# A change to a kernel

A Trainium2 kernel in raw Bass. Each change is traced through the code before it is run; then its result is given, and at the end why.

## The inputs

From the reference program:

~~~python
kernel_name = 'mk_gnn_ffn_d1_gnn_r16_8f972c'
~~~

The reference program's inputs, by name, type and shape:

~~~text
x: float32 [1250, 256]
src: int32 [40000]
dst: int32 [40000]
L0_gnn_W_l: float32 [256, 256]
L0_gnn_W_r: float32 [256, 256]
L0_gnn_att: float32 [4, 64]
L0_gnn_bias: float32 [256]
L0_gnn_gamma: float32 [256]
L0_gnn_beta: float32 [256]
L0_ffn_Wr: float32 [256, 64]
L0_ffn_br: float32 [64]
L0_ffn_W1: float32 [64, 256, 512]
L0_ffn_b1: float32 [64, 512]
L0_ffn_W2: float32 [64, 512, 256]
L0_ffn_b2: float32 [64, 256]
~~~

## The kernel

This version passes the check below. Parts that the changes do not touch are left out, as marked.

~~~python
from contextlib import ExitStack
import numpy as np
import concourse.bass as bass
from concourse import mybir
ALU = mybir.AluOpType
ACT = mybir.ActivationFunctionType
AX_X = mybir.AxisListType.X
F32 = mybir.dt.float32
BF16 = mybir.dt.bfloat16
I32 = mybir.dt.int32
P = 128
N, D = 1250, 256
E = 40000
HEADS, HD = 4, 64
HX = HD + 2
DX = HEADS * HX
NW = -(-N // P)
NREM = N - (NW - 1) * P
NPAD = NW * P
TILES = -(-E // P)
U = 3
# ... lines 22 to 28 stand in the diff
STEPS = NI // U
ROWS = TILES + 1
# ... lines 31 to 37 stand in the diff
NE, HID, TOPK = 64, 512, 2
KC, HC = D // P, HID // P
CAP = 96
RING = 16
RG, GS, AHEAD = 20, 8, 3
LAG = 14
RM, RT, RL, RA = LAG + 2, 3, 3, 3
XR, YR = RING // 2, RING // 4
# ... lines 46 to 49 left out
        self.eng, self.sem, self.n = eng, sem, 0
# ... lines 51 to 54 left out
    def then(self, ins):
        self(ins)
        self.eng.wait_ge(self.sem, self.n)
def col(ap, *sizes):
    shape = list(ap.shape)
# ... lines 60 to 63 left out
def load_weights(eng, W1, W2, w1, w2, w_in, q, e):
    eng.dma_start(w1[q][:, :, :], W1[bass.ds(e, 1), :, :].rearrange("e (p c) n -> (e p) c n", c=KC)).then_inc(w_in[q], 16)
    eng.dma_start(w2[q][:, :, :], W2[bass.ds(e, 1), :, :].rearrange("e (p m) n -> (e p) m n", m=HC)).then_inc(w_in[q], 16)
def clear(eng, of, zslot, zout, lo, n):
    eng.dma_start(of.rearrange("(b s) f -> s b f", s=CAP)[:, bass.ds(lo, n), :],
                  zslot[:, :].unsqueeze(1).broadcast_to([CAP, n, D])).then_inc(zout, 16)
def load_rel(eng, rel_d, relb, rel_in, b):
    eng.dma_start(relb[:, :], rel_d[b * B:(b + 1) * B, :].rearrange("(o u) e -> o (u e)", o=1)
                  .broadcast_to([P, B * P])).then_inc(rel_in, 16)
def gather_group(nc, G, xl_tab, srcI, gathered, g):
    for u in range(U):
        nc.gpsimd.indirect_dma_start(out=G[:, g % RG, u * DX:(u + 1) * DX], out_offset=None, in_=xl_tab,
                                     in_offset=bass.IndirectOffsetOnAxis(ap=srcI[:, g * U + u:g * U + u + 1], axis=0)
                                     ).then_inc(gathered[g % GS], 16)
def load_windows(pe, regs, wrow, s):
    pe.load(regs, wrow[0:1, s, 0:U])
    return [pe.snap(x, min_val=0, max_val=NW - 1) for x in regs]
def gnn_moe(nc, x, src, dst, Wl, Wr, att, bias, gamma, beta, Rw, Rb, W1, b1, W2, b2, out):
    with ExitStack() as ctx:
        def sb(name, shape, dt=F32):
            return ctx.enter_context(nc.sbuf_tensor(name, shape, dt))
        def dram(name, shape, dt=F32):
            return nc.dram_tensor(name, shape, dt, kind="Internal").ap()
        def sem(name):
            return ctx.enter_context(nc.semaphore(name))
        srcp = dram("srcp", [ROWS, P], I32)
# ... lines 90 to 98 stand in the diff
        prow = sb("prow", [P, 1])
        iota32 = sb("iota32", [P, P])
        xs = sb("xs", [P, NW, D])
        xn = sb("xn", [P, NW, D])
        bg = sb("bg", [P, 3, D])
# ... lines 104 to 107 left out
        with ExitStack() as graph:
            def gsb(name, shape, dt=F32):
                return graph.enter_context(nc.sbuf_tensor(name, shape, dt))
            wrow = gsb("wrow", [1, STEPS, WPAD], I32)
            xr3 = gsb("xr3", [P, NW * 3 * DX], BF16)
            attb = gsb("attb", [P, DX])
            identb = gsb("identb", [P, P], BF16)
            srcI = gsb("srcI", [P, NI], I32)
            G = gsb("G", [P, RG, U * DX])
            gathered = [sem(f"gathered{r}") for r in range(GS)]
            zslot = gsb("zslot", [CAP, D])
# ... lines 119 to 125 stand in the diff
            graph_phase(nc, locals())
        for q in range(RING):
            w1.append(ctx.enter_context(nc.sbuf_tensor(f"w1_{q}", [P, KC, HID], F32)))
            w2.append(ctx.enter_context(nc.sbuf_tensor(f"w2_{q}", [P, HC, D], F32)))
        h_in = sb("h_in", [P, NW, D])
# ... lines 131 to 136 left out
        sums.close()
        expert_phase(nc, locals())
        overflow_phase(nc, locals())
# ... lines 140 to 148 stand in the diff
        def sem(name):
            return ctx.enter_context(nc.semaphore(name))
        iotai = sb("iotai", [P, NI], I32)
        Wlr = sb("Wlr", [P, KC, 2, DX])
# ... lines 153 to 156 left out
        before = sb("before", [P, CH, NI])
# ... lines 158 to 172 left out
        xlr = sb("xlr", [P, NW, 2, DX])
        Watt = sb("Watt", [P, KC * 2, HEADS])
        watp = sb("watp", [P, KC, 2 * D])
        rem = sb("rem", [P, NW, DX])
# ... lines 177 to 183 stand in the diff
        dstF = sb("dstF", [CI, CH, P])
        clampd = sb("clampd", [CI, CH, P])
        relm = sb("relm", [CI, CH, P])
        rel16 = sb("rel16", [CI, CH, P], BF16)
        psT = ctx.enter_context(nc.psum_tensor("psT", [P, 2, 512], F32))
# ... lines 189 to 191 left out
        psE = psT
        x_in, w_in, c_in, pad_set, tables, last_in, items_in, xl_out = map(sem, (
            "x_in", "w_in", "c_in", "pad_set", "tables", "last_in", "items_in", "xl_out"))
        consts, dv, rooted, normed, xT_ps, xT_sb, proj, xlr_sb, before_set, t_ps, t_set, rel_set, rel_ps = map(
# ... lines 196 to 198 left out
        gd_set, srcI_set, tab_set, ends_out, endr_set = map(sem, ("gd_set", "srcI_set", "tab_set", "ends_out", "endr_set"))
# ... lines 200 to 208 left out
        def _(sp):
            sp.wait_ge(zeroed, 1)
            sp.dma_start(xs[:, 0:NW - 1, :], x[0:(NW - 1) * P, :].rearrange("(w p) f -> p w f", p=P)).then_inc(x_in, 16)
            sp.dma_start(xs[0:NREM, NW - 1, :], x[(NW - 1) * P:N, :]).then_inc(x_in, 16)
            for j, W in enumerate((Wl, Wr)):
                for c in range(KC):
                    sp.dma_start(by_head(Wlr[:, c, j, :])[:, :, 0:HD],
                                 W[c * P:(c + 1) * P, :].rearrange("p (h d) -> p h d", d=HD)).then_inc(w_in, 16)
            sp.wait_ge(rel16_set, 1)
            sp.dma_start(rel_d.rearrange("(c k) e -> k c e", c=CH), rel16[:, :, :]).then_inc(rel_out, 16)
            sp.wait_ge(xlr_sb, NW // 2)
            sp.dma_start(xl_tab.rearrange("(w p) f -> p w f", p=P), xlr[:, :, 0, :]).then_inc(xl_out, 16)
            sp.wait_ge(gd_set, 1)
            for k, e in enumerate((0, P - 1)):
                sp.dma_start(ends_d[k, k:k + NI].rearrange("(c p) -> p c", c=CH), gd[:, :, e],
                             allow_slow_non_contiguous=True).then_inc(ends_out, 16)
# ... lines 225 to 238 stand in the diff
                flat = tab.rearrange("t e -> (t e)")
                act.dma_start(flat[0:E].rearrange("(a b) -> a b", a=16), a.rearrange("(a b) -> a b", a=16)).then_inc(tables, 16)
                act.wait_ge(pad_set, 2)
# ... lines 242 to 244 left out
            for c in range(CH):
                n = min(P, TILES - c * P)
                act.dma_start(lastd[0:n, c:c + 1], dstp[c * P:c * P + n, P - 1:P],
                              allow_slow_non_contiguous=True).then_inc(last_in, 16)
            act.wait_ge(zeroed, 3)
            act.dma_start(by_head(attb[:, :])[:, :, 0:HD], att.unsqueeze(0).broadcast_to([P, HEADS, HD])).then_inc(c_in, 16)
            for i, a in enumerate((bias, gamma, beta)):
                act.dma_start(bg[:, i, :], a.unsqueeze(0).broadcast_to([P, D])).then_inc(c_in, 16)
# ... lines 253 to 258 left out
            for j in range(2):
                for i in range(NW // 2):
                    n = j * (NW // 2) + i
                    act.wait_ge(proj, n + 1)
                    nc.scalar.copy(xlr[:, 2 * i:2 * i + 2, j, :], psX[:, n % 2, :, 0:DX]).then_inc(xlr_sb, 1)
                    if j == 1:
                        act.wait_ge(xlr_sb, n + 1)
                        nc.scalar.copy(xr3_part(i, 0), xlr[:, 2 * i:2 * i + 2, 1, :]).then_inc(xr_hi, 1)
            act.wait_ge(c_in, 64)
        @block.gpsimd
        def _(g):
            nc.gpsimd.memset(ident[:, :], 0.0).then_inc(consts, 1)
# ... lines 271 to 275 left out
            nc.gpsimd.iota(iotai[:, :], pattern=[[1, NI]], base=0, channel_multiplier=0).then_inc(iotas, 1)
# ... lines 277 to 291 left out
        def _(pe):
# ... lines 293 to 332 left out
        def _(dve):
# ... lines 334 to 364 left out
            for w in range(NW):
                nc.vector.tensor_scalar(xn[:, w, :], xs[:, w, :], mv[:, w, 0:1], rstd[:, w:w + 1],
                                        ALU.subtract, ALU.mult).then_inc(normed, 1)
# ... lines 368 to 372 left out
            nc.vector.tensor_scalar(tcol_i[:, :], psJ[0:CI, 0:CH], float(ROWS - 1), None, ALU.min).then_inc(t_set, 1)
# ... lines 374 to 379 left out
            dve.wait_ge(dv, c.n)
# ... lines 381 to 391 left out
            dve.wait_ge(dv, c.n)
# ... lines 393 to 399 left out
            for j in range(CH):
                last = nc.vector.tensor_scalar(gd[:, j, :], clampd[:, j, :], wcol[:, j:j + 1], None, ALU.add)
                c(last) if j < CH - 1 else last.then_inc(gd_set, 1)
            dve.wait_ge(rel_ps, 1)
            nc.vector.tensor_copy(srcI[:, 0:NI], psE[:, 0, 0:NI]).then_inc(srcI_set, 1)
# ... lines 405 to 419 stand in the diff
                dve.wait_ge(xr_hi, i + 1)
                c.then(V.tensor_tensor(rem[:, 2 * i:2 * i + 2, :], xr, part[0], ALU.subtract))
                c.then(V.tensor_copy(part[1], rem[:, 2 * i:2 * i + 2, :]))
# ... lines 423 to 431 stand in the diff
            return ctx.enter_context(nc.sbuf_tensor(name, shape, dt))
        def sem(name):
            return ctx.enter_context(nc.semaphore(name))
        MT = [sb(f"MT{r}", [P, U * P], BF16) for r in range(RT)]
# ... lines 436 to 494 stand in the diff
            sp.wait_ge(zset, 1)
            n = 0
            for b in range(NB):
                for of, lo, m in ((xs_d, 0, NE + OVB), (ys_d, NE, OVB)):
                    first, last = lo + b * m // NB, lo + (b + 1) * m // NB
# ... lines 500 to 502 left out
                if b + 2 < NB:
                    sp.wait_ge(onehot, GPB * (b + 1))
                    load_rel(sp, rel_d, relb[b % 2], rel_in[b % 2], b + 2)
                    sp.wait_ge(alpha, b + 1)
                    load_tabs(sp, b + 2)
            sp.wait_ge(zout, 16 * n)
        @block.gpsimd
        def _(g):
# ... lines 511 to 516 stand in the diff
            nc.gpsimd.tensor_tensor(xs[:, :, :], xs[:, :, :], bg[:, 2, :].unsqueeze(1).broadcast_to([P, NW, D]), ALU.add
                                    ).then_inc(folded, 1)
            nc.gpsimd.tensor_scalar(xn[:, :, :], xn[:, :, :], -1.0, None, ALU.add).then_inc(folded, 1)
# ... lines 520 to 591 stand in the diff
                        if (k, u) == (2, 2):
                            turn_ends(b, 1)
# ... lines 594 to 597 left out
                    if s >= LAG:
                        aggregate(s - LAG, u, old[u])
# ... lines 600 to 634 stand in the diff
            c = Chain(dve, dv)
            def build_onehot(s):
                b, k = s // GPB, s % GPB
                if k == 0:
# ... lines 639 to 649 stand in the diff
                V.tensor_tensor(every, every, attb[:, :].unsqueeze(1).broadcast_to([P, U, DX]), ALU.mult).then_inc(att_mul, 1)
            def score(s):
                b, k = s // GPB, s % GPB
# ... lines 653 to 758 stand in the diff
                if 0 <= s - LAG + 1 < STEPS:
                    weight(s - LAG + 1)
# ... lines 761 to 773 stand in the diff
def route_phase(nc, v):
    (ident, prow, iota32, Rw, Rb, b1, xs_d, h_in, gates, slot, nov, ovx, b1T) = (v[k] for k in (
        "ident prow iota32 Rw Rb b1 xs_d h_in gates slot nov ovx b1T").split())
    (bg, xs, xn, agg, W1, W2, w1, w2, w_in) = (v[k] for k in "bg xs xn agg W1 W2 w1 w2 w_in".split())
# ... lines 778 to 781 left out
    with ExitStack() as ctx:
        def sb(name, shape, dt=F32):
            return ctx.enter_context(nc.sbuf_tensor(name, shape, dt))
        def sem(name):
            return ctx.enter_context(nc.semaphore(name))
# ... lines 787 to 820 left out
        psT = ctx.enter_context(nc.psum_tensor("psTr", [P, 2, 512], F32))
# ... lines 822 to 824 left out
        rw_in, dv, consts = sem("rw_in"), sem("dv_route"), sem("consts_r")
# ... lines 826 to 830 left out
        lg_ps, picked, ranked, shifted, expd, slots, moved, ov_set, ov_ps = map(
# ... lines 832 to 834 left out
        def _(sp):
# ... lines 836 to 842 left out
        def _(act):
# ... lines 844 to 860 left out
        def _(g):
            G = nc.gpsimd
# ... lines 863 to 881 left out
        def _(pe):
            pe.wait_ge(rw_in, 48)
            for j, ws in enumerate(GROUPS):
# ... lines 885 to 891 left out
                for w in ws:
                    pe.wait_ge(hT_sb, w + 1)
                    to = psL[:, j, (w - ws[0]) * NE:(w - ws[0] + 1) * NE]
# ... lines 895 to 914 left out
        def _(dve):
# ... lines 916 to 961 left out
            for j, ws in enumerate(GROUPS):
# ... lines 963 to 977 left out
                last = V.tensor_tensor(both[:, lo:hi, :], pick[:, 0, lo:hi, :], pick[:, 1, lo:hi, :], ALU.add)
# ... lines 979 to 996 left out
            for bank, lo, hi in PARTS:
                n, at = hi - lo, (lo - bank * B1W) * NE
# ... lines 999 to 1018 left out
def expert_phase(nc, v):
    (ident, W1, W2, b2, xs_d, ys_d, b1T) = (v[k] for k in "ident W1 W2 b2 xs_d ys_d b1T".split())
    w1, w2, w_in = (v[k] for k in "w1 w2 w_in".split())
    with ExitStack() as ctx:
        def sb(name, shape, dt=F32):
            return ctx.enter_context(nc.sbuf_tensor(name, shape, dt))
        def sem(name):
            return ctx.enter_context(nc.semaphore(name))
        b2e = [sb(f"b2e_{r}", [CAP, D]) for r in range(XR)]
        X = [sb(f"X{r}", [CAP, D]) for r in range(XR)]
# ... lines 1029 to 1034 left out
        psT = ctx.enter_context(nc.psum_tensor("psHT", [P, 2, 512], F32))
# ... lines 1036 to 1053 left out
        def _(sp):
# ... lines 1055 to 1070 left out
        def _(g):
# ... lines 1072 to 1080 left out
        def _(pe):
# ... lines 1082 to 1091 left out
            def first(grp, r):
# ... lines 1093 to 1132 left out
        def _(dve):
# ... lines 1134 to 1158 left out
        def _(act):
# ... lines 1160 to 1183 left out
def overflow_phase(nc, v):
    (ident, W1, W2, b2, xs_d, ys_d, b1T, nov, ovx) = (v[k] for k in "ident W1 W2 b2 xs_d ys_d b1T nov ovx".split())
    with ExitStack() as ctx:
        def sb(name, shape, dt=F32):
            return ctx.enter_context(nc.sbuf_tensor(name, shape, dt))
        def sem(name):
            return ctx.enter_context(nc.semaphore(name))
# ... lines 1191 to 1193 left out
        X = sb("oX", [CAP, D])
# ... lines 1195 to 1204 left out
        def _(sp):
# ... lines 1206 to 1219 left out
        def _(pe):
# ... lines 1221 to 1239 left out
        def _(dve):
# ... lines 1241 to 1255 left out
def combine_phase(nc, v):
    out, xs, ys_d, slot, gates, fetched = (v[k] for k in "out xs ys_d slot gates fetched".split())
    with ExitStack() as ctx:
        def sem(name):
            return ctx.enter_context(nc.semaphore(name))
# ... lines 1261 to 1264 left out
        def _(g):
# ... lines 1266 to 1272 left out
        def _(dve):
# ... lines 1274 to 1282 left out
        def _(sp):
# ... lines 1284 to 1303 left out
~~~

## The check

Each version is built for the chip and then run in the instruction-level simulator with its race detector on. The run must end, and the outputs must be finite and agree with the reference within bounds. A version can fail by a data race, a semaphore race, a deadlock, NaN or inf, wrong values, a read of memory that it has not written, or a refusal by the build. The simulator fills memory that was never written with NaN and refuses most reads of bytes that still belong to an earlier tile. The race detector takes semaphore waits and drains, with what follows from them, as order. Queue order serves between TensorE's matmuls and transposes, except in the row-tile case below; on another engine it does not order a compute instruction's write after an earlier compute instruction's read, whatever the distance. It also counts as data races, when nothing orders them, two engines on one PSUM bank and 32-partition quadrant, reads included; two matmuls from different row tiles of one tiling mode into one bank and quadrant; and two Pool instructions in which different Q7 cores both read or both write the same 16 partitions, the cores being counted from each operand's start partition. A wait on an engine's compute instruction covers its earlier compute instructions. Most reads of SBUF or PSUM bytes last written under another tensor's name are refused, padding included.

## Change 1, to the kernel above

~~~diff
--- before.py
+++ after.py
@@ -22,7 +22,8 @@
 B = 27
 NI = -(-(TILES + NW - 1) // B) * B
 NB, GPB = NI // B, B // U
-RB = HEADS * (B + 1)
+BJ = B + 1
+RB = HEADS * BJ
 CH = 3
 CI = NI // CH
 assert B % U == 0 and NI % CH == 0 and CI <= P and RB <= P
@@ -31,7 +32,10 @@
 EPAD = ROWS * P - E
 BIG = 1e30
 WPAD = 4
-TAB = P + 1
+T_MASK, T_PEN, T_GO = 0, P, 2 * P + 1
+T_END = [3 * P + 2 + k * P for k in range(4)]
+TAB = T_END[-1] + P
+MG = 6
 SLOPE = 0.2
 LN_EPS = 1e-5
 SM_EPS = 1e-16
@@ -90,9 +94,9 @@
         dstp = dram("dstp", [ROWS, P], I32)
         xl_tab = dram("xl_tab", [NPAD, DX])
         rel_d = dram("rel_d", [NI, P], BF16)
-        tab_d = dram("tab_d", [NI, 3 * TAB])
+        tab_d = dram("tab_d", [NB, BJ, TAB])
         ends_d = dram("ends_d", [2, NI + 1])
-        thr_d = dram("thr_d", [NB, 4, B + 1])
+        thr_d = dram("thr_d", [NB, 4, BJ])
         xs_d = dram("xs_d", [SLOTS, D])
         ys_d = dram("ys_d", [SLOTS, D])
         ident = sb("ident", [P, P])
@@ -119,7 +123,7 @@
             zset, zout = sem("zslot_set"), sem("zslot_out")
             relb = [gsb(f"relb{b}", [P, B * P], BF16) for b in range(2)]
             rel_in = [sem(f"rel_in{b}") for b in range(2)]
-            endr = gsb("endr", [1, 2, NI + 1])
+            marks = G[0:1, RG - MG:RG, :].rearrange("o g f -> o (g f)")
             ends_in, tab_out = sem("ends_in"), sem("tab_out")
             node_phase(nc, locals())
             agg = sums.enter_context(nc.psum_tensor("agg", [P, NW * D], F32))
@@ -140,9 +144,9 @@
         combine_phase(nc, locals())
 def node_phase(nc, v):
     (x, src, dst, Wl, Wr, att, bias, gamma, beta, srcp, dstp, xl_tab, rel_d, tab_d, ends_d, ident, identb, prow, iota32,
-     xs, xn, xr3, attb, bg, srcI, wrow, G, gathered, relb, rel_in, endr, ends_in, tab_out, zslot, zset) = (v[k] for k in (
+     xs, xn, xr3, attb, bg, srcI, wrow, G, gathered, relb, rel_in, marks, ends_in, tab_out, zslot, zset) = (v[k] for k in (
          "x src dst Wl Wr att bias gamma beta srcp dstp xl_tab rel_d tab_d ends_d ident identb prow iota32 "
-         "xs xn xr3 attb bg srcI wrow G gathered relb rel_in endr ends_in tab_out zslot zset").split())
+         "xs xn xr3 attb bg srcI wrow G gathered relb rel_in marks ends_in tab_out zslot zset").split())
     with ExitStack() as ctx:
         def sb(name, shape, dt=F32):
             return ctx.enter_context(nc.sbuf_tensor(name, shape, dt))
@@ -177,7 +181,8 @@
         valid = sb("valid", [CI, CH, P])
         gd = sb("gd", [CI, CH, P])
         cut = sb("cut", [CI, CH, P])
-        tab = sb("tab", [CI, CH, 3, TAB])
+        tab = G[0:CI, 4:8, :].rearrange("p g f -> p (g f)")[:, 0:CH * TAB].rearrange("p (c m) -> p c m", c=CH)
+        lead = G[0:1, 8:10, :].rearrange("o g f -> o (g f)")[:, 0:TAB]
         srcT = sb("srcT", [CI, CH, P], I32)
         dstT = sb("dstT", [CI, CH, P], I32)
         srcF = sb("srcF", [CI, CH, P])
@@ -225,14 +230,16 @@
             sp.wait_ge(rel_out, 16)
             for b in range(2):
                 load_rel(sp, rel_d, relb[b], rel_in[b], b)
-            sp.wait_ge(tab_set, 3)
-            sp.dma_start(tab_d.rearrange("(c k) m -> k c m", c=CH), tab[:, :, :, :].rearrange("p c k m -> p c (k m)")
-                         ).then_inc(tab_out, 16)
+            sp.wait_ge(tab_set, 3 + 3 * CH)
+            for b in range(NB):
+                c, k = b * B // CI, b * B % CI
+                sp.dma_start(tab_d[b, 1:BJ, :], tab[k:k + B, c, :]).then_inc(tab_out, 16)
+            sp.dma_start(tab_d[:, 0:1, :].rearrange("b o m -> o b m"), lead[:, :].unsqueeze(1).broadcast_to([1, NB, TAB])).then_inc(tab_out, 16)
             sp.wait_ge(ends_out, 32)
             sp.wait_ge(endr_set, 1)
             for k in range(2):
-                sp.dma_start(endr[0:1, k, k:k + NI], ends_d[k:k + 1, k:k + NI]).then_inc(ends_in, 16)
-            sp.wait_ge(tab_out, 16)
+                sp.dma_start(marks[:, k * (NI + 2):k * (NI + 2) + NI], ends_d[k:k + 1, k:k + NI]).then_inc(ends_in, 16)
+            sp.wait_ge(tab_out, 16 * (NB + 1))
         @block.scalar
         def _(act):
             for i, (tab, a) in enumerate(((srcp, src), (dstp, dst))):
@@ -405,15 +412,27 @@
             dve.wait_ge(gd_set, 1)
             V = nc.vector
             c(V.memset(cut[:, :, :], 1.0))
-            c(V.memset(tab[:, :, :, :], 0.0))
-            c(V.memset(endr[:, 0, :], -1.0))
-            c(V.memset(endr[:, 1, :], -2.0))
+            c(V.memset(tab[:, :, :], 0.0))
+            c(V.memset(lead[:, :], 0.0))
+            c(V.memset(marks[:, 0:NI + 1], -1.0))
+            c(V.memset(marks[:, NI + 1:2 * (NI + 1)], -2.0))
             dve.wait_ge(dv, c.n)
             dve.sem_inc(endr_set, 1)
+            c(V.memset(lead[:, T_PEN:T_PEN + 1], -BIG))
+            c(V.memset(lead[:, T_END[1]:T_END[1] + P], 1.0))
+            c(V.memset(lead[:, T_END[2]:T_END[2] + P], -BIG))
             c.then(V.tensor_tensor(cut[:, :, 1:P], gd[:, :, 1:P], gd[:, :, 0:P - 1], ALU.not_equal))
-            V.tensor_scalar(tab[:, :, 0, 0:P], valid[:, :, :], -1.0, 3 * BIG, ALU.add, ALU.mult).then_inc(tab_set, 1)
-            V.tensor_scalar(tab[:, :, 1, 0:P], cut[:, :, :], -BIG, None, ALU.mult).then_inc(tab_set, 1)
-            V.tensor_scalar(tab[:, :, 2, 0:P], cut[:, :, :], 0.0, None, ALU.is_equal).then_inc(tab_set, 1)
+            V.tensor_scalar(tab[:, :, T_MASK:T_MASK + P], valid[:, :, :], -1.0, 3 * BIG, ALU.add, ALU.mult).then_inc(tab_set, 1)
+            V.tensor_scalar(tab[:, :, T_PEN:T_PEN + P], cut[:, :, :], -BIG, None, ALU.mult).then_inc(tab_set, 1)
+            V.tensor_scalar(tab[:, :, T_GO:T_GO + P], cut[:, :, :], 0.0, None, ALU.is_equal).then_inc(tab_set, 1)
+            for j, e in enumerate((0, P - 1)):
+                for k in range(CH):
+                    V.tensor_scalar(tab[:, k, T_END[j]:T_END[j] + P], gd[:, k, :], gd[:, k, e:e + 1], None, ALU.is_equal
+                                    ).then_inc(tab_set, 1)
+            dve.wait_ge(tab_set, 3 + 2 * CH)
+            for k in range(CH):
+                V.tensor_scalar(tab[:, k, T_END[2]:T_END[2] + 2 * P], tab[:, k, T_END[0]:T_END[0] + 2 * P], -1.0, BIG, ALU.add, ALU.mult
+                                ).then_inc(tab_set, 1)
             for i in range(NW // 2):
                 xr = xlr[:, 2 * i:2 * i + 2, 1, :]
                 part = [xr3_part(i, j) for j in range(3)]
@@ -423,9 +442,9 @@
                 c(V.tensor_tensor(part[2], rem[:, 2 * i:2 * i + 2, :], part[1], ALU.subtract))
             dve.wait_ge(dv, c.n)
 def graph_phase(nc, v):
-    (xl_tab, rel_d, tab_d, thr_d, ident, identb, prow, bg, xs, xn, xr3, attb, srcI, wrow, G, gathered, relb, rel_in, endr,
+    (xl_tab, rel_d, tab_d, thr_d, ident, identb, prow, bg, xs, xn, xr3, attb, srcI, wrow, G, gathered, relb, rel_in, marks,
      ends_in, zslot, zset, zout, xs_d, ys_d, agg) = (v[k] for k in (
-         "xl_tab rel_d tab_d thr_d ident identb prow bg xs xn xr3 attb srcI wrow G gathered relb rel_in endr "
+         "xl_tab rel_d tab_d thr_d ident identb prow bg xs xn xr3 attb srcI wrow G gathered relb rel_in marks "
          "ends_in zslot zset zout xs_d ys_d agg").split())
     with ExitStack() as ctx:
         def sb(name, shape, dt=F32):
@@ -436,59 +455,64 @@
         L = [sb(f"L{r}", [P, U * DX]) for r in range(RL)]
         M = sb("M", [P, RM, U * P])
         msg = [sb(f"msg{r}", [P, U * D]) for r in range(RA)]
-        S = sb("S", [P, 2, HEADS, B + 1])
+        S = sb("S", [P, 2, HEADS, BJ])
         A = sb("A", [P, 2, B, HEADS])
-        tabs = [sb(f"tabs{b}", [RB, 3, TAB]) for b in range(2)]
+        tabs = [sb(f"tabs{b}", [RB, TAB]) for b in range(2)]
         thr = [sb(f"thr{b}", [1, 4, RB]) for b in range(2)]
         X = sb("X", [RB, P])
-        fwd = sb("fwd", [RB, P])
-        tot = sb("tot", [RB, P])
+        FT = sb("FT", [RB, 2 * P])
+        fwd, tot = FT[:, 0:P], FT[:, P:2 * P]
+        endc = sb("endc", [RB, 2])
         cin = sb("cin", [RB, 2])
-        cmax = sb("cmax", [1, 2, 2, RB + 2])
-        csum = sb("csum", [1, 2, 2, RB + 2])
-        grown = sb("grown", [1, HEADS])
-        kept = sb("kept", [1, HEADS])
-        ratio = sb("ratio", [1, HEADS])
+        pm = sb("pm", [RB, 1])
+        q = sb("q", [RB, 1])
+        sel = sb("sel", [RB, HEADS])
+        isd = sb("isd", [RB, 2])
+        rden = sb("rden", [RB, 1])
+        rsel = sb("rsel", [RB, HEADS])
+        cmax = sb("cmax", [1, 2, RB + BJ])
+        csum = sb("csum", [1, 2, RB + BJ])
         begins = sb("begins", [P, 2, 2])
         gcol = sb("gcol", [P, HEADS])
         zero = sb("zero", [P, 512], BF16)
-        one = sb("one", [1, P])
-        link = sb("link", [1, NI + 1])
-        solid = sb("solid", [1, NI])
-        linkb = sb("linkb", [1, NB, B])
-        linkpen = sb("linkpen", [1, 2, NI])
-        thr4 = sb("thr4", [1, NB, 4, B + 1])
+        one = sb("one", [RB, P])
         psE = ctx.enter_context(nc.psum_tensor("psE", [P, 2, 512], F32))
         psS = ctx.enter_context(nc.psum_tensor("psS", [P, 512], F32))
-        rowF, rowB = psS[0:1, 128:128 + RB + 1], psS[0:1, 248:248 + RB + 1]
-        colC, colR, alphaT = psS[0:RB, 368:370], psS[:, 372:372 + HEADS], psS[:, 384:384 + RB]
+        rowF, rowB = psS[0:1, 128:128 + RB], psS[0:1, 248:248 + RB]
+        colC, colD, colR, alphaT = psS[0:RB, 368:370], psS[0:RB, 370:372], psS[:, 372:372 + HEADS], psS[:, 384:384 + RB]
         onehot, expanded, evacuated = sem("onehot"), sem("expanded"), sem("evacuated")
-        att_mul, scored, weighted, agged = sem("att_mul"), sem("scored"), sem("weighted"), sem("agged")
+        att_mul, scored, weighted, shared, agged = sem("att_mul"), sem("scored"), sem("weighted"), sem("shared"), sem("agged")
         dv = sem("dv_graph")
         init, rows_set, marks_out = sem("init"), sem("rows_set"), sem("marks_out")
         tabs_in = [sem(f"tabs_in{b}") for b in range(2)]
         scores_ps, ends_set, rows_ps, carried, cin_ps = map(sem, ("scores_ps", "ends_set", "rows_ps", "carried", "cin_ps"))
-        shifted, expd, edge_set, edge_exp, kept_set = map(sem, ("shifted", "expd", "edge_set", "edge_exp", "kept_set"))
-        ratio_set, rescaled = sem("ratio_set"), sem("rescaled")
+        shifted, expd, rescaled = map(sem, ("shifted", "expd", "rescaled"))
         alpha, alpha_ps, alpha_set = sem("alpha"), sem("alpha_ps"), sem("alpha_set")
         folded = sem("folded")
         block = ctx.enter_context(nc.Block())
+        link, solid = marks[:, 2 * (NI + 1):3 * (NI + 1)], marks[:, 3 * (NI + 1):3 * (NI + 1) + NI]
+        rest = marks[:, 4 * (NI + 1):]
+        linkb, linkpen = rest[:, 0:NI], rest[:, NI:3 * NI].rearrange("o (k i) -> o k i", k=2)
+        thr4 = rest[:, 3 * NI:3 * NI + 4 * NB * BJ].rearrange("o (b k j) -> o b k j", b=NB, k=4)
         def load_tabs(sp, b):
-            q = b % 2
             for h in range(HEADS):
-                sp.dma_start(tabs[q][h * (B + 1):h * (B + 1) + B, :, :].rearrange("p k m -> p (k m)"),
-                             tab_d[b * B:(b + 1) * B, :]).then_inc(tabs_in[q], 16)
-            sp.dma_start(thr[q][0:1, :, :].rearrange("o k (h j) -> o k h j", h=HEADS),
-                         thr_d[b:b + 1, :, :].unsqueeze(2).broadcast_to([1, 4, HEADS, B + 1])).then_inc(tabs_in[q], 16)
+                sp.dma_start(tabs[b % 2][h * BJ:(h + 1) * BJ, :], tab_d[b, :, :]).then_inc(tabs_in[b % 2], 16)
+            sp.dma_start(thr[b % 2][0:1, :, :].rearrange("o k (h j) -> o k h j", h=HEADS),
+                         thr_d[b:b + 1, :, :].unsqueeze(2).broadcast_to([1, 4, HEADS, BJ])).then_inc(tabs_in[b % 2], 16)
         @block.sync
         def _(sp):
             sp.wait_ge(rows_set, 4)
-            sp.dma_start(thr_d.unsqueeze(0), thr4[:, :, :, :]).then_inc(marks_out, 16)
-            for k, at, row in ((1, 0, linkpen[:, 0, :]), (1, P, linkpen[:, 1, :]), (2, 0, link[:, 0:NI]),
-                               (2, P, linkb[:, :, :].rearrange("o b i -> o (b i)"))):
-                sp.dma_start(tab_d[:, k * TAB + at:k * TAB + at + 1].rearrange("k o -> o k"), row,
-                             allow_slow_non_contiguous=True).then_inc(marks_out, 16)
-            sp.wait_ge(marks_out, 16 * 5)
+            sp.dma_start(thr_d.unsqueeze(0), thr4).then_inc(marks_out, 16)
+            def mark(at, first, row):
+                to = tab_d[:, first:first + row.shape[-1], at:at + 1].rearrange("b j o -> o b j")
+                sp.dma_start(to, row, allow_slow_non_contiguous=True).then_inc(marks_out, 16)
+            def by_block(row):
+                return row.rearrange("o (b i) -> o b i", i=B)
+            for first, last, before, after in ((T_PEN, T_PEN + P, linkpen[:, 0, :], linkpen[:, 1, :]), (T_GO, T_GO + P, link[:, 0:NI], linkb)):
+                mark(first, 1, by_block(before))
+                mark(last, 1, by_block(after))
+                mark(last, 0, by_block(before)[:, :, 0:1])
+            sp.wait_ge(marks_out, 16 * 7)
             sp.wait_ge(init, 1)
             for b in range(2):
                 load_tabs(sp, b)
@@ -511,6 +535,8 @@
             for s in range(AHEAD, STEPS):
                 if s >= GS:
                     g.wait_ge(expanded, U * (s - GS + 1))
+                if s == RG - MG:
+                    g.wait_ge(marks_out, 16 * 7)
                 if s >= RG:
                     g.wait_ge(agged, s - RG + 1)
                 gather_group(nc, G, xl_tab, srcI, gathered, s)
@@ -520,72 +546,70 @@
             g.wait_ge(folded, 2)
         @block.tensor
         def _(pe):
-            fresh = [pe.alloc_register(f"window{u}") for u in range(U)]
-            stale = [pe.alloc_register(f"agg_window{u}") for u in range(U)]
+            fresh = [[pe.alloc_register(f"window{k}_{u}") for u in range(U)] for k in range(2)]
+            stale = [[pe.alloc_register(f"agg_window{k}_{u}") for u in range(U)] for k in range(2)]
             pe.wait_ge(init, 1)
             for j in range(NW * D // 512):
                 nc.tensor.matmul(agg[:, j * 512:(j + 1) * 512], zero[:, 0:P], zero[:, :], start=True, stop=False,
                                  skip_group_check=True)
             def expand(s, u, w):
-                i, q = s * U + u, (s * U + u) % 2
+                i, e = s * U + u, (s * U + u) % 2
                 if u == 0:
                     pe.wait_ge(onehot, s + 1)
                 if i >= 2:
                     pe.wait_ge(evacuated, i - 1)
                 mt = MT[s % RT][:, u * P:(u + 1) * P]
-                nc.tensor.matmul(psE[:, q, DX:DX + P], mt, identb[:, :], start=True, stop=True)
+                nc.tensor.matmul(psE[:, e, DX:DX + P], mt, identb[:, :], start=True, stop=True)
                 for j in range(3):
-                    nc.tensor.matmul(psE[:, q, 0:DX], mt, xr3[:, bass.ds(w * (3 * DX) + j * DX, DX)], start=(j == 0), stop=False)
+                    nc.tensor.matmul(psE[:, e, 0:DX], mt, xr3[:, bass.ds(w * (3 * DX) + j * DX, DX)], start=(j == 0), stop=False)
                 if u == 0:
                     pe.wait_ge(gathered[s % GS], 16 * U * (s // GS + 1))
-                nc.tensor.matmul(psE[:, q, 0:DX], ident[:, :], G[:, s % RG, u * DX:(u + 1) * DX], start=False, stop=True
+                nc.tensor.matmul(psE[:, e, 0:DX], ident[:, :], G[:, s % RG, u * DX:(u + 1) * DX], start=False, stop=True
                                  ).then_inc(expanded, 1)
             def aggregate(s, u, w):
                 if u == 0:
                     pe.wait_ge(weighted, s + 1)
                     if s % GPB == 0 and s > 0:
                         pe.wait_ge(rescaled, s // GPB)
+                if u == U - 1:
+                    pe.wait_ge(shared, s + 1)
                 last = nc.tensor.matmul(agg[:, bass.ds(w * D, D)], M[:, s % RM, u * P:(u + 1) * P],
                                         msg[s % RA][:, u * D:(u + 1) * D], start=False, stop=False, skip_group_check=True)
                 if u == U - 1:
                     last.then_inc(agged, 1)
             def turn_scores(b):
                 pe.wait_ge(scored, GPB * (b + 1))
-                nc.tensor.transpose(psS[0:RB, 0:P], S[:, b % 2, :, :].rearrange("p h i -> p (h i)"), ident[:, :]).then_inc(scores_ps, 1)
+                nc.tensor.transpose(psS[0:RB, 0:P], S[:, b % 2, :, :].rearrange("p h j -> p (h j)"), ident[:, :]).then_inc(scores_ps, 1)
             def turn_ends(b, r):
                 pe.wait_ge(ends_set, 2 * b + r + 1)
-                if r:
-                    pe.wait_ge(kept_set, b + 1)
-                before = kept[0:1, :] if r else cmax[0:1, (b + 1) % 2, 0, B:RB:B + 1]
-                for row, end in ((rowF, fwd[:, P - 1:P]), (rowB, tot[:, 0:1])):
-                    nc.tensor.transpose(row[:, 1:RB + 1], end, ident[0:RB, 0:RB])
-                    last = nc.tensor.matmul(row[:, 0:RB:B + 1], one[0:1, 0:1], before, start=True, stop=True)
-                last.then_inc(rows_ps, 1)
+                first, last = (endc[:, 1:2], endc[:, 0:1]) if r else (tot[:, 0:1], fwd[:, P - 1:P])
+                nc.tensor.transpose(rowF, last, ident[0:RB, 0:RB])
+                nc.tensor.transpose(rowB, first, ident[0:RB, 0:RB]).then_inc(rows_ps, 1)
             def turn_carry(b, r):
                 pe.wait_ge(carried, 4 * b + 2 * r + 2)
                 of = csum if r else cmax
-                nc.tensor.transpose(colC[:, 0:1], of[0:1, b % 2, 0, 0:RB], ident[0:1, 0:1])
-                last = nc.tensor.transpose(colC[:, 1:2], of[0:1, b % 2, 1, 2:RB + 2], ident[0:1, 0:1])
-                if r:
-                    pe.wait_ge(ratio_set, b + 1)
-                    last = nc.tensor.matmul(colR, one[0:1, :], ratio[0:1, :], start=True, stop=True)
-                last.then_inc(cin_ps, 1)
+                nc.tensor.transpose(colC[:, 0:1], of[0:1, 0, 0:RB], ident[0:1, 0:1])
+                nc.tensor.transpose(colD[:, r:r + 1], of[0:1, 0, BJ:BJ + RB], ident[0:1, 0:1])
+                nc.tensor.transpose(colC[:, 1:2], of[0:1, 1, 1:RB + 1], ident[0:1, 0:1]).then_inc(cin_ps, 1)
             def turn_alpha(b):
                 pe.wait_ge(alpha, b + 1)
+                nc.tensor.matmul(colR, one[:, :], rsel[:, :], start=True, stop=True)
                 nc.tensor.transpose(alphaT, X[:, :], ident[0:RB, 0:RB]).then_inc(alpha_ps, 1)
+            nxt = load_windows(pe, fresh[0], wrow, 0)
             for s in range(STEPS + LAG):
                 b, k = s // GPB - 1, s % GPB
-                if s < STEPS:
-                    new = load_windows(pe, fresh, wrow, s)
-                if s >= LAG:
-                    old = load_windows(pe, stale, wrow, s - LAG)
+                new, old = nxt, (nxt_old if s >= LAG else None)
                 for u in range(U):
                     if s < STEPS:
                         expand(s, u, new[u])
+                    if u == 0 and s + 1 < STEPS:
+                        nxt = load_windows(pe, fresh[(s + 1) % 2], wrow, s + 1)
+                    if u == 1 and s + 1 >= LAG and s + 1 < STEPS + LAG:
+                        nxt_old = load_windows(pe, stale[(s + 1) % 2], wrow, s + 1 - LAG)
                     if 0 <= b < NB:
                         if (k, u) == (1, 0):
                             turn_scores(b)
-                        if (k, u) == (1, 2):
+                        if (k, u) == (1, 1):
                             turn_ends(b, 0)
                         if (k, u) == (2, 0):
                             turn_carry(b, 0)
@@ -600,35 +624,45 @@
         @block.scalar
         def _(act):
             def evacuate(s, u):
-                i, q = s * U + u, (s * U + u) % 2
+                i, e = s * U + u, (s * U + u) % 2
                 act.wait_ge(expanded, i + 1)
                 if u == 0 and s >= RL:
                     act.wait_ge(scored, s - RL + 1)
                 if u == 0 and s >= RM:
                     act.wait_ge(agged, s - RM + 1)
-                nc.scalar.activation(L[s % RL][:, u * DX:(u + 1) * DX], psE[:, q, 0:DX], ACT.Relu)
-                nc.scalar.copy(M[:, s % RM, u * P:(u + 1) * P], psE[:, q, DX:DX + P]).then_inc(evacuated, 1)
+                nc.scalar.activation(L[s % RL][:, u * DX:(u + 1) * DX], psE[:, e, 0:DX], ACT.Relu)
+                nc.scalar.copy(M[:, s % RM, u * P:(u + 1) * P], psE[:, e, DX:DX + P]).then_inc(evacuated, 1)
             def exps(b):
-                act.wait_ge(edge_set, b + 1)
-                nc.scalar.activation(grown[0:1, :], grown[0:1, :], ACT.Exp).then_inc(edge_exp, 1)
                 act.wait_ge(shifted, b + 1)
                 nc.scalar.activation(X[:, :], X[:, :], ACT.Exp, scale=-1.0).then_inc(expd, 1)
             def copy_alpha(b):
                 act.wait_ge(alpha_ps, b + 1)
                 if b >= 2:
                     act.wait_ge(weighted, GPB * (b - 1))
-                nc.scalar.copy(A[:, b % 2, :, :], alphaT.rearrange("p (h i) -> p i h", h=HEADS)[:, 0:B, :]).then_inc(alpha_set, 1)
+                nc.scalar.copy(A[:, b % 2, :, :], alphaT.rearrange("p (h j) -> p j h", h=HEADS)[:, 1:BJ, :]).then_inc(alpha_set, 1)
+                act.wait_ge(alpha_set, b + 1)
+            def weigh_head(s, h):
+                u, b, k = U - 1, s // GPB, s % GPB
+                if h == 0 and s >= RA:
+                    act.wait_ge(agged, s - RA + 1)
+                last = nc.scalar.activation(msg[s % RA][:, u * D + h * HD:u * D + (h + 1) * HD],
+                                            G[:, s % RG, u * DX + h * HX:u * DX + h * HX + HD], ACT.Copy,
+                                            scale=A[:, b % 2, k * U + u, h:h + 1])
+                if h == HEADS - 1:
+                    last.then_inc(shared, 1)
             for s in range(STEPS + LAG):
                 b, k = s // GPB - 1, s % GPB
                 for u in range(U):
                     if s < STEPS:
                         evacuate(s, u)
                     if 0 <= b < NB:
-                        if (k, u) == (2, 0):
+                        if (k, u) == (2, 1):
                             exps(b)
                         if (k, u) == (4, 0):
                             copy_alpha(b)
-            act.wait_ge(alpha_set, NB)
+                    if 0 <= s - LAG + 1 < STEPS:
+                        for h in ((0,), (1,), (2, 3))[u]:
+                            weigh_head(s - LAG + 1, h)
         @block.vector
         def _(dve):
             V = nc.vector
@@ -639,11 +673,11 @@
                     dve.wait_ge(rel_in[b % 2], 16 * (b // 2 + 1))
                 if s >= RT:
                     dve.wait_ge(expanded, U * (s - RT + 1))
+                V.tensor_scalar(MT[s % RT][:, :], relb[b % 2][:, k * U * P:(k + 1) * U * P], prow[:, 0:1], None, ALU.is_equal
+                                ).then_inc(onehot, 1)
                 if k == 0:
                     c(V.tensor_scalar(begins[:, b % 2, 0:1], relb[b % 2][:, 0:1], prow[:, 0:1], None, ALU.is_equal))
                     c(V.tensor_scalar(begins[:, b % 2, 1:2], relb[b % 2][:, 0:1], prow[:, 0:1], None, ALU.not_equal))
-                V.tensor_scalar(MT[s % RT][:, :], relb[b % 2][:, k * U * P:(k + 1) * U * P], prow[:, 0:1], None, ALU.is_equal
-                                ).then_inc(onehot, 1)
             def attend(s):
                 dve.wait_ge(evacuated, U * (s + 1))
                 every = L[s % RL][:, :].rearrange("p (u f) -> p u f", u=U)
@@ -653,106 +687,103 @@
                 dve.wait_ge(att_mul, s + 1)
                 if k == 0 and b >= 2:
                     dve.wait_ge(scores_ps, b - 1)
-                V.tensor_reduce(S[:, b % 2, :, k * U:(k + 1) * U].rearrange("p h u -> p u h"),
+                V.tensor_reduce(S[:, b % 2, :, 1 + k * U:1 + (k + 1) * U].rearrange("p h u -> p u h"),
                                 L[s % RL][:, :].rearrange("p (u h f) -> p u h f", u=U, h=HEADS), AX_X, ALU.add).then_inc(scored, 1)
             def weight(s):
-                b, k = s // GPB, s % GPB
+                b, k, n = s // GPB, s % GPB, U - 1
                 if k == 0:
                     dve.wait_ge(alpha_set, b + 1)
                 if s >= RA:
                     dve.wait_ge(agged, s - RA + 1)
-                V.tensor_tensor(msg[s % RA][:, :].rearrange("p (q d) -> p q d", d=HD),
-                                G[:, s % RG, :].rearrange("p (q f) -> p q f", f=HX)[:, :, 0:HD],
-                                A[:, b % 2, k * U:(k + 1) * U, :].rearrange("p u h -> p (u h)").unsqueeze(2)
-                                .broadcast_to([P, U * HEADS, HD]), ALU.mult).then_inc(weighted, 1)
+                V.tensor_tensor(msg[s % RA][:, 0:n * D].rearrange("p (q d) -> p q d", d=HD),
+                                G[:, s % RG, 0:n * DX].rearrange("p (q f) -> p q f", f=HX)[:, :, 0:HD],
+                                A[:, b % 2, k * U:k * U + n, :].rearrange("p u h -> p (u h)").unsqueeze(2)
+                                .broadcast_to([P, n * HEADS, HD]), ALU.mult).then_inc(weighted, 1)
             def rescale(b):
                 dve.wait_ge(agged, GPB * b)
-                w = dve.value_load(wrow[0:1, GPB * b, 0:1], min_val=0, max_val=NW - 1)
-                rows = agg[:, bass.ds(w * D, D)].rearrange("p (h d) -> p h d", h=HEADS)
+                rows = agg[:, bass.ds(windows[b] * D, D)].rearrange("p (h d) -> p h d", h=HEADS)
                 V.tensor_tensor(rows, rows, gcol[:, :].unsqueeze(2).broadcast_to([P, HEADS, HD]), ALU.mult).then_inc(rescaled, 1)
-            def scan_max(b, at_first, at_last):
-                pen = tabs[b % 2][:, 1, :]
-                c.then(V.tensor_tensor_scan(fwd[:, :], pen[:, 0:P], X[:, :], at_first, ALU.add, ALU.max))
-                return V.tensor_tensor_scan(tot[:, ::-1], pen[:, 1:P + 1][:, ::-1], fwd[:, ::-1], at_last, ALU.add, ALU.max)
+            def scan_back(b):
+                return V.tensor_tensor_scan(tot[:, ::-1], tabs[b % 2][:, T_PEN + 1:T_PEN + P + 1][:, ::-1], fwd[:, ::-1], -BIG, ALU.add, ALU.max)
             def scan_rows(b, r):
                 to, first, (op0, op1), kinds = ((cmax, -BIG, (ALU.add, ALU.max), (0, 1)), (csum, 0.0, (ALU.mult, ALU.add), (2, 3)))[r]
                 dve.wait_ge(rows_ps, 2 * b + r + 1)
-                V.tensor_tensor_scan(to[0:1, b % 2, 0, 0:RB], thr[b % 2][:, kinds[0], :], rowF[:, 0:RB], first, op0, op1
+                V.tensor_tensor_scan(to[0:1, 0, 1:RB + 1], thr[b % 2][:, kinds[0], :], rowF, first, op0, op1
                                      ).then_inc(carried, 1)
-                V.tensor_tensor_scan(to[0:1, b % 2, 1, 0:RB][:, ::-1], thr[b % 2][:, kinds[1], ::-1], rowB[:, 0:RB][:, ::-1], first, op0, op1
+                V.tensor_tensor_scan(to[0:1, 1, 0:RB][:, ::-1], thr[b % 2][:, kinds[1], ::-1], rowB[:, ::-1], first, op0, op1
                                      ).then_inc(carried, 1)
-                dve.wait_ge(carried, 4 * b + 2 * r + 2)
             def local_max(b):
                 dve.wait_ge(scores_ps, b + 1)
                 dve.wait_ge(tabs_in[b % 2], 16 * (HEADS + 1) * (b // 2 + 1))
-                c.then(V.tensor_tensor(X[:, :], psS[0:RB, 0:P], tabs[b % 2][:, 0, 0:P], ALU.add))
-                scan_max(b, -BIG, -BIG).then_inc(ends_set, 1)
-            def row_max(b):
-                scan_rows(b, 0)
-                V.tensor_tensor(grown[0:1, :], cmax[0:1, (b + 1) % 2, 0, B:RB:B + 1], cmax[0:1, b % 2, 1, 0:RB:B + 1], ALU.subtract
-                                ).then_inc(edge_set, 1)
+                c.then(V.scalar_tensor_tensor(out=X[:, :], in0=psS[0:RB, 0:P], scalar=pm[:, 0:1], in1=tabs[b % 2][:, T_MASK:T_MASK + P],
+                                              op0=ALU.add, op1=ALU.add))
+                c.then(V.tensor_tensor_scan(fwd, tabs[b % 2][:, T_PEN:T_PEN + P], X[:, :], -BIG, ALU.add, ALU.max))
+                scan_back(b).then_inc(ends_set, 1)
             def full_max(b):
                 dve.wait_ge(cin_ps, 2 * b + 1)
-                c.then(V.tensor_copy(cin[:, :], colC))
-                c.then(scan_max(b, cin[:, 0:1], cin[:, 1:2]))
-                V.scalar_tensor_tensor(out=X[:, :], in0=tot[:, :], scalar=-BIG, in1=X[:, :], op0=ALU.max, op1=ALU.subtract
+                c.then(V.tensor_tensor(cin[:, :], colC, tabs[b % 2][:, T_PEN:T_PEN + P + 1:P], ALU.add))
+                for j in range(2):
+                    c.then(V.scalar_tensor_tensor(out=tot, in0=tabs[b % 2][:, T_END[2 + j]:T_END[2 + j] + P], scalar=cin[:, j:j + 1], in1=tot,
+                                                  op0=ALU.add, op1=ALU.max))
+                V.scalar_tensor_tensor(out=X[:, :], in0=tot, scalar=-BIG, in1=X[:, :], op0=ALU.max, op1=ALU.subtract
                                        ).then_inc(shifted, 1)
             def local_sum(b):
-                dve.wait_ge(edge_exp, b + 1)
-                V.tensor_tensor(kept[0:1, :], csum[0:1, (b + 1) % 2, 0, B:RB:B + 1], grown[0:1, :], ALU.mult).then_inc(kept_set, 1)
                 dve.wait_ge(expd, b + 1)
-                scan_sum(b, 0.0)
-                V.tensor_tensor_scan(tot[:, ::-1], tabs[b % 2][:, 1, 1:P + 1][:, ::-1], fwd[:, ::-1], -BIG, ALU.add, ALU.max
-                                     ).then_inc(ends_set, 1)
-            def scan_sum(b, at_first):
-                c.then(V.tensor_tensor_scan(fwd[:, :], tabs[b % 2][:, 2, 0:P], X[:, :], at_first, ALU.mult, ALU.add))
-            def row_sum(b):
-                scan_rows(b, 1)
-                dve.wait_ge(kept_set, b + 1)
-                c.then(V.tensor_scalar(ratio[0:1, :], csum[0:1, b % 2, 1, 0:RB:B + 1], SM_EPS, None, ALU.add))
-                c.then(V.reciprocal(ratio[0:1, :], ratio[0:1, :]))
-                V.tensor_tensor(ratio[0:1, :], ratio[0:1, :], kept[0:1, :], ALU.mult).then_inc(ratio_set, 1)
+                c.then(V.tensor_tensor_scan(fwd, tabs[b % 2][:, T_GO:T_GO + P], X[:, :], 0.0, ALU.mult, ALU.add))
+                c.then(scan_back(b))
+                V.tensor_scalar(endc[:, :], FT[:, P - 1:P + 1], q[:, 0:1], None, ALU.mult).then_inc(ends_set, 1)
             def full_sum(b):
                 dve.wait_ge(cin_ps, 2 * b + 2)
-                c.then(V.tensor_copy(cin[:, :], colC))
-                scan_sum(b, cin[:, 0:1])
-                c.then(V.scalar_tensor_tensor(out=fwd[:, P - 1:P], in0=tabs[b % 2][:, 2, P:P + 1], scalar=cin[:, 1:2],
-                                              in1=fwd[:, P - 1:P], op0=ALU.mult, op1=ALU.add))
-                c.then(V.tensor_tensor_scan(tot[:, ::-1], tabs[b % 2][:, 1, 1:P + 1][:, ::-1], fwd[:, ::-1], -BIG, ALU.add, ALU.max))
-                c.then(V.tensor_scalar(tot[:, :], tot[:, :], SM_EPS, None, ALU.add))
-                c.then(V.reciprocal(tot[:, :], tot[:, :]))
-                c(V.tensor_scalar(gcol[:, :], colR, begins[:, b % 2, 0:1], begins[:, b % 2, 1:2], ALU.mult, ALU.add))
-                V.tensor_tensor(X[:, :], X[:, :], tot[:, :], ALU.mult).then_inc(alpha, 1)
+                c.then(V.tensor_tensor(cin[:, :], colC, tabs[b % 2][:, T_GO:T_GO + P + 1:P], ALU.mult))
+                dve.wait_ge(ends_set, 2 * b + 2)
+                c(V.tensor_scalar(pm[:, :], colD[:, 0:1], isd[:, 0:1], None, ALU.mult))
+                c(V.tensor_scalar(q[:, :], colD[:, 1:2], isd[:, 0:1], isd[:, 1:2], ALU.mult, ALU.add))
+                for j in range(2):
+                    c.then(V.scalar_tensor_tensor(out=tot, in0=tabs[b % 2][:, T_END[j]:T_END[j] + P], scalar=cin[:, j:j + 1], in1=tot,
+                                                  op0=ALU.mult, op1=ALU.add))
+                c(V.tensor_tensor(rden[:, :], endc[:, 0:1], cin[:, 1:2], ALU.add))
+                c.then(V.tensor_scalar(tot, tot, SM_EPS, None, ALU.add))
+                c(V.reciprocal(rden[:, :], rden[:, :]))
+                c.then(V.reciprocal(tot, tot))
+                c(V.tensor_scalar(rsel[:, :], sel[:, :], endc[:, 0:1], rden[:, 0:1], ALU.mult, ALU.mult))
+                V.tensor_tensor(X[:, :], X[:, :], tot, ALU.mult).then_inc(alpha, 1)
                 dve.wait_ge(dv, c.n)
-            for a, x in ((zero, 0.0), (one, 1.0), (S, 0.0), (cmax, -BIG), (csum, 0.0), (tabs[0], 0.0), (tabs[1], 0.0), (thr4, 0.0),
-                         (linkb, 0.0)):
+            def scale_column(b):
+                dve.wait_ge(alpha_ps, b + 1)
+                c.then(V.tensor_scalar(gcol[:, :], colR, begins[:, b % 2, 0:1], begins[:, b % 2, 1:2], ALU.mult, ALU.add))
+            windows = [dve.value_load(wrow[0:1, GPB * b, 0:1], min_val=0, max_val=NW - 1) for b in range(NB)]
+            for a, x in ((zero, 0.0), (one, 1.0), (S, 0.0), (cmax, -BIG), (csum, 0.0), (q, 1.0)):
                 c(V.memset(a[tuple(slice(None) for _ in a.shape)], x))
+            c(V.memset(linkb, 0.0))
+            c(V.memset(rest[:, 3 * NI:3 * NI + 4 * NB * BJ], 0.0))
+            for h in range(HEADS):
+                c(V.tensor_scalar(sel[:, h:h + 1], prow[0:RB, :], float(h * BJ), None, ALU.is_equal))
+            dve.wait_ge(dv, c.n)
+            c.then(V.tensor_reduce(isd[:, 0:1], sel[:, :], AX_X, ALU.add))
+            c(V.tensor_scalar(isd[:, 1:2], isd[:, 0:1], -1.0, 1.0, ALU.mult, ALU.add))
+            c(V.tensor_scalar(pm[:, :], isd[:, 0:1], -BIG, None, ALU.mult))
             dve.wait_ge(dv, c.n)
             dve.sem_inc(init, 1)
             build_onehot(0)
             dve.wait_ge(ends_in, 32)
-            c(V.tensor_tensor(link[:, :], endr[:, 0, :], endr[:, 1, :], ALU.is_equal))
-            c.then(V.tensor_tensor(solid[:, :], endr[:, 0, 0:NI], endr[:, 1, 1:NI + 1], ALU.is_equal))
+            c(V.tensor_tensor(link, marks[:, 0:NI + 1], marks[:, NI + 1:2 * (NI + 1)], ALU.is_equal))
+            c.then(V.tensor_tensor(solid, marks[:, 0:NI], marks[:, NI + 2:2 * (NI + 1)], ALU.is_equal))
             def by_block(row):
                 return row.rearrange("o (b i) -> o b i", i=B)
             here, after = by_block(link[:, 0:NI]), by_block(link[:, 1:NI + 1])
-            c(V.tensor_tensor(thr4[:, :, 2, 1:B + 1], here, by_block(solid[:, :]), ALU.mult))
-            c(V.tensor_tensor(thr4[:, :, 3, 1:B], after[:, :, 0:B - 1], by_block(solid[:, :])[:, :, 0:B - 1], ALU.mult))
+            c(V.tensor_tensor(thr4[:, :, 2, 1:BJ], here, by_block(solid), ALU.mult))
+            c(V.tensor_tensor(thr4[:, :, 3, 1:B], after[:, :, 0:B - 1], by_block(solid)[:, :, 0:B - 1], ALU.mult))
             c(V.tensor_copy(thr4[:, :, 3, 0:1], here[:, :, 0:1]))
-            c(V.tensor_copy(linkb[:, :, 0:B - 1], after[:, :, 0:B - 1]))
+            c(V.tensor_copy(by_block(linkb)[:, :, 0:B - 1], after[:, :, 0:B - 1]))
             dve.wait_ge(dv, c.n)
             V.tensor_scalar(linkpen[:, 0, :], link[:, 0:NI], -1.0, BIG, ALU.add, ALU.mult).then_inc(rows_set, 1)
-            V.tensor_scalar(linkpen[:, 1, :], linkb[:, :, :].rearrange("o b i -> o (b i)"), -1.0, BIG, ALU.add, ALU.mult).then_inc(rows_set, 1)
+            V.tensor_scalar(linkpen[:, 1, :], linkb, -1.0, BIG, ALU.add, ALU.mult).then_inc(rows_set, 1)
             for k in range(2):
                 V.tensor_scalar(thr4[:, :, k, :], thr4[:, :, 2 + k, :], -1.0, BIG, ALU.add, ALU.mult).then_inc(rows_set, 1)
             for s in range(STEPS + LAG):
                 b, k = s // GPB - 1, s % GPB
                 run = 0 <= b < NB
-                if run and k == 2:
-                    full_max(b)
-                if run and k == 3:
-                    row_sum(b)
-                if 1 <= b and k == LAG - GPB:
+                if b >= 1 and k == LAG - GPB:
                     rescale(b)
                 if s + 1 < STEPS:
                     build_onehot(s + 1)
@@ -761,13 +792,19 @@
                 if run and k == 1:
                     local_max(b)
                 if run and k == 2:
+                    full_max(b)
+                if run and k == 3:
+                    scan_rows(b, 1)
+                if b >= 1 and b < NB and k == 4:
+                    scale_column(b)
+                if 1 <= s <= STEPS:
+                    attend(s - 1)
+                if run and k == 1:
+                    scan_rows(b, 0)
+                if run and k == 2:
                     local_sum(b)
                 if run and k == 3:
                     full_sum(b)
-                if 1 <= s <= STEPS:
-                    attend(s - 1)
-                if run and k == 1:
-                    row_max(b)
                 if 1 <= s <= STEPS:
                     score(s - 1)
             dve.wait_ge(agged, STEPS)
~~~

### Trace

1. Hunks in order.
 - Constants: BJ=28, RB=112, TAB from 129 to 898, T_MASK/T_PEN/T_GO/T_END, MG=6.
 - DRAM: `tab_d` becomes [12,28,898].
 - Aliases: `endr` becomes `marks` (G slots 14-19); `tab` is G slots 4-7 and `lead` is slots 8-9.
 - Node SP: 13 stores on `tab_out`, plus the `ends_in` loads. Node DVE: `lead`, T_END columns, `tab_set` to 12.
 - Graph tensors: FT, endc, pm, q, sel, isd, rden, rsel, single cmax/csum, psS columns with colD, semaphore `shared`.
 - SP: seven DMAs on `marks_out`. Pool: one wait at s=14.
 - PE: prefetched windows, plain end transposes, colD, colR in `turn_alpha`. ACT: `weigh_head` for u=2. DVE: new softmax arithmetic and order.

2. Sizes. NI=324, NB=12, GPB=9, STEPS=108, CI=108. A G slot has 792 floats. `tab` needs 3·898=2694 of 3168; `lead` needs 898 of 1584. `marks` has 4752: end rows 0-649, link 650-974, solid 975-1298, then `rest` from 1300 with 324+648+1344=2316 of 3452. Everything fits. T_PEN=128 (last 256), T_GO=257 (last 385), T_END=386,514,642,770; the final column is 897. SBUF use shrinks by the removed rows and grows about 4 KiB for `tabs`.

3. Do gathers overwrite the aliases early? The node phase gathers groups 0-2 (AHEAD=3) into slots 0-2. Slots 4-9 are rewritten in the graph block, after node SP's `sp.wait_ge(tab_out, 16 * (NB + 1))`: 12 block stores plus one lead store is 13. Slot 14 waits `marks_out` 112: one thr store plus 2·3 marks is 7·16. Those follow `rows_set` 4, which covers DVE's earlier accesses to marks. All closed.

4. Node ordering. `tab_set` is 3+6+3=12=3+3·CH. The penalty copies wait for 9 before reading T_END[0..1]. `lead` is cleared, waited through `dv`, then partly set; `c.then` on cut follows. End rows land at 0..323 and 326..649, matching old indices k; the memsets precede `endr_set`. Block b stores `tab[k:k+27, c]`, for b=5 c=1, k=27: tile 135=108+27. Correct.

5. Marks. Row 0 of a block is the lead; `mark(last, 0, ...)` writes its link to the block's first tile, rows 1-27 take `before` and `after`. The cells are disjoint, and node stores are complete. `tabs` rows are filled entirely by 4·28 rows, so the removed memset leaves nothing unwritten. Five increments match `16 * (HEADS + 1)`.

6. Scan indices. The forward scan writes 1..112, colC0 reads 0..111 (previous row), and colD reads 28..139 of width 140. For lead h·28 that is result h·28+27, the head's last. Backward writes 0..111 and reads 1..112. Edge entries come from the memset. thr at j=0 resets the forward scan, so each head starts from its lead. Non-lead rows multiply finite colD by isd=0. Row 27 multiplies the next head by link 0. Consistent.

7. psS bank. Could DVE's `colR` read meet ACT's `alphaT` read? Both wait on `alpha_ps` in their own functions, and the PSUM page counts read against read in one bank and quadrant as a collision. At s=9(b+1)+4 DVE first runs `weight(9b)`, where k=0 gives `dve.wait_ge(alpha_set, b + 1)`; ACT's copy has completed. That precedes `scale_column(b)`. The next PE write, `turn_scores(b+1)`, waits on `scored`, later on DVE. Other PE writes follow ends_set, carried or alpha, each after DVE's reads. Closed.

8. DVE hazards. The Trainium skill's VectorE page says DRAIN does not protect same-engine reads after writes, so each needs a wait. In `full_max`, `c.then` on cin covers `scan_back`. In `local_sum`, fwd and tot are waited before endc; X is fenced by `expd`. In `full_sum`, `ends_set` 2b+2 precedes q's overwrite; rden's add is covered by the next `c.then`, its reciprocal by the one after. rsel precedes the `alpha` increment. gcol is waited before `rescale`. The single cmax/csum are reused only after `cin_ps` waits. The new begins order is still covered by onehot 9(b+1).

9. ACT's A and msg. `copy_alpha` now waits for its own copy before reading A. Overwriting A[b%2] follows reads of block b-2, whose last group is 9b-10; ACT has since waited agged well past that, and agged follows `shared`. msg reuse waits agged s-2. G reuse waits agged, which covers ACT's read through `pe.wait_ge(shared, s + 1)`. The first two tiles remain under `weighted`.

10. Deadlock. At k=1: PE transposes scores, DVE `local_max`, PE ends at (1,1), DVE `scan_rows(b,0)` after attend, which needs only ACT iteration s-1. At k=2: PE carry (2,0), DVE `full_max`, ACT `exps` at (2,1) after expand(s,1), DVE `local_sum`, PE ends (2,2). PE needs shared for group s-14, produced in ACT iteration s-1. No cycle shows. The placements of `turn_carry(b,1)` and `turn_alpha` are left out. `rescale(b)` at k=5 waits agged 9b, last aggregated in PE iteration k=4.

11. Registers. `nxt` for s+1 goes to the other parity set while `new` is in use; `nxt_old` is first loaded at s=13 for group 0. The guards end at s=121. Fine.

12. Arithmetic. Lead X is pm, scaled by exp and q; rsel = endc0·rden gives old/(old+new), or 1 when unlinked. For b=0, q=1 and pm=-BIG give 1. T_END adds carries only on first and last runs. Does rden lose SM_EPS dangerously? A non-lead row whose last run is wholly masked has sum 0, rden=inf, and 0·inf is NaN that colR's contraction would spread. Split tiles could join masked tails to real nodes only if clamping does so; the pad value, the clamp and `valid` stand in omitted lines. `lastd` reads the last tile's padded end and NI allows only TILES+NW-1 items plus slack, which suggests pads inside window 9 and perhaps valid. This cannot be closed fully.

13. Operands. PSUM appears as at most one input per DVE instruction, partitions start at 0, and the stepped slices give two columns each. ACTIVATE takes a [P,1] scale per the ScalarE page.

14. No certain fault is found. The riskiest new access is colR beside alphaT, closed by the `alpha_set` wait in `weight`. The remaining risk is the eps-free reciprocal on a fully masked last run, resting on unseen lines. The forecast is a pass, with NaN as the main alternative.

Verdict before the run: it passes the check (chance of passing: 73 in 100).

### Result

The version produced NaN or inf.

~~~text
NonfiniteError: rden has 4 nonfinite elements, 3.571428571428571%
~~~

## Trying a fix

Step 12 found this. The 4 nonfinite elements of `rden` are one row per head, 4 of 112, which is 3.571428571428571%. Their `endc[:, 0:1]` plus `cin[:, 1:2]` is zero, likely a masked last run. `SM_EPS` must enter before `V.reciprocal(rden[:, :], rden[:, :])`, as the removed ratio had it.

~~~diff
--- before.py
+++ after.py
@@ -742,5 +742,5 @@
                     c.then(V.scalar_tensor_tensor(out=tot, in0=tabs[b % 2][:, T_END[j]:T_END[j] + P], scalar=cin[:, j:j + 1], in1=tot,
                                                   op0=ALU.mult, op1=ALU.add))
-                c(V.tensor_tensor(rden[:, :], endc[:, 0:1], cin[:, 1:2], ALU.add))
+                c(V.scalar_tensor_tensor(out=rden[:, :], in0=endc[:, 0:1], scalar=SM_EPS, in1=cin[:, 1:2], op0=ALU.add, op1=ALU.add))
                 c.then(V.tensor_scalar(tot, tot, SM_EPS, None, ALU.add))
                 c(V.reciprocal(rden[:, :], rden[:, :]))
~~~

A zero sum now gives a reciprocal near 1e16, finite in fp32, and `sel` or `endc` turns it into zero in `rsel`. Normal sums barely move. The instruction count, the waits and the space stay the same, and the immediate scalar follows the form used in `full_max`. Blocks after the first bad one have not been seen to run, so wrong values or a race there remain possible, but a pass is likely. Chance of passing: 88 in 100.

The patched version passed the check.

The run confirms that a floored denominator leaves nothing nonfinite and passes the check; the patched version was not run on a chip. The patch cures the fault: it changes one sum, adds no wait and gives up no overlap or part of the change. The try states "one row per head" as fact, but the message gives only a count, so that pattern and the masked run remain likely, not shown.

## Why change 1 failed

The deciding rule is arithmetic in the code: `rden` is the reciprocal of a sum with no floor, taken on all 112 rows, and a zero sum gives inf. The message reports it there, at `rden`. Nothing later would have repaired it: a factor of 0 in `sel` does not screen an infinite `rden`, since 0 times inf is NaN, and `nc.tensor.matmul(colR, one[:, :], rsel[:, :], ...)` sums over all rows. The removed `row_sum` was protected by its own floor, and it used the heads' edge entries alone. A chip would likely be harmed too, through the same contraction; not run.

The trace in hindsight. Step 12 asked the right question, "Does rden lose SM_EPS dangerously?", then left it open, and step 14 forecast a pass. It assumed the pads might count as valid. The printed numbers show that padding items had to be weighed: at most TILES+NW-1 = 322 items are needed, NI is 324, and `tcol_i` is clamped to `ROWS - 1` = 313. At least two items are therefore spare. Tile 313 starts at edge 40064, past E = 40000, and the clamp suggests that the spare items read it. The lines that compute their tile and set `valid` are not printed. If they read that tile and padding is masked, the sums of those items are 0 in every head, and a zero denominator follows by the last block. Those would be at least 8 rows, so the reported count likely comes from an earlier block. The floor kept for `tot`, on the line after the sum for `rden`, was a second printed sign.

To carry over. When a per-head reciprocal is widened to every row and then selected by multiplying with 0, check that each unselected row, padding items included, has a nonzero denominator. Check also that any epsilon in the removed form survives.
